# A change to a kernel

A Trainium2 kernel in raw Bass. Each change is traced through the code before it is run; then its result is given, and at the end why.

## The inputs

From the reference program:

~~~python
kernel_name = 'mk_gnn_preln_d4_gnn_r64_c2c470'
~~~

The reference program's inputs, by name, type and shape:

~~~text
x: float32 [100000, 128]
src: int32 [25000]
dst: int32 [25000]
edge_attr_3: float32 [25000, 3]
edge_attr_32: float32 [25000, 32]
edge_weight: float32 [25000]
L0_gnn_We: float32 [3, 32, 128]
L0_gnn_be: float32 [3, 128]
L0_gnn_W1: float32 [3, 128, 128]
L0_gnn_b1: float32 [3, 128]
L0_gnn_W2: float32 [3, 128, 128]
L0_gnn_b2: float32 [3, 128]
L0_gnn_gamma: float32 [3, 128]
L0_gnn_beta: float32 [3, 128]
L2_gnn_Wq: float32 [128, 128]
L2_gnn_Wk: float32 [128, 128]
L2_gnn_Wv: float32 [128, 128]
L2_gnn_We: float32 [3, 4]
L2_gnn_Wo: float32 [128, 128]
L2_gnn_bo: float32 [128]
L2_gnn_Wm: float32 [256, 128]
L2_gnn_bm: float32 [128]
L3_gnn_W1: float32 [128, 128]
L3_gnn_b1: float32 [128]
L3_gnn_W2: float32 [128, 128]
L3_gnn_b2: float32 [128]
~~~

## The kernel

This version passes the check below. Parts that the changes do not touch are left out, as marked.

~~~python
import concourse.bass as bass
from concourse import mybir
from contextlib import ExitStack, contextmanager
F32 = mybir.dt.float32
BF16 = mybir.dt.bfloat16
I32 = mybir.dt.int32
ALU = mybir.AluOpType
ACT = mybir.ActivationFunctionType
AX = mybir.AxisListType
REDUCE_MAX = bass.bass_isa.ReduceOp.max
P = 128
N = 100000
E = 25000
CH = 512
U = 4
GRP = U * CH
HALF = GRP // 2
GD = -(-N // GRP)
NP = GD * GRP
GE = -(-E // HALF)
EP = GE * HALF
ET = EP // P
ZR = EP
# ... lines 24 to 35 left out
        self.eng, self.sem, self.per, self.k, self.base = eng, sem, per, 0, 0
# ... lines 37 to 44 left out
def groups(eng, n, start=0, written=None, ended=0):
    written = start + 1 if written is None else written
# ... lines 47 to 54 left out
def reuse(eng, sem, n):
    if not isinstance(n, int) or n > 0:
        eng.wait_ge(sem, n)
def apart(eng, passed):
    eng.sem_inc(passed, 1)
# ... lines 60 to 63 left out
def build(nc, ctx, A, out):
# ... lines 65 to 69 left out
    def sem(name):
        own_sems.append(nc.alloc_semaphore(name))
        return own_sems[-1]
# ... lines 73 to 79 left out
    bank = [ctx.enter_context(nc.psum_tensor(f"psum{i}", [P, U, CH], F32)) for i in range(2)]
# ... lines 81 to 88 left out
    ze, he = dram("ze", [P, GE * GRP], F32), dram("he", [P, GE * GRP], F32)
    xe = dram("xe", [GE * GRP, P], F32)
    agg = [dram(f"agg{i}", [EP + P, P], F32) for i in range(2)]
# ... lines 92 to 99 left out
    def tiles(ap, row, n):
        return ap[bass.ds(row, n * P), :].rearrange("(t p) f -> p t f", p=P)
    ident = keep("ident", [P, P])
# ... lines 103 to 107 left out
    wm = keep("wm", [P, 2, P])
# ... lines 109 to 111 left out
    wg1, wg2 = keep("wg1", [P, P]), keep("wg2", [P, P])
    gcols = keep("gcols", [P, 3])
    b2_row = keep("b2_row", [P, P])
    w_om = keep("w_om", [P, P])
    c_row = keep("c_row", [P, U, P])
    c_parts = keep("c_parts", [P, U, P], BF16)
    three = keep("three", [P, P], BF16)
    tenth = keep("tenth", [P, P])
    row0 = keep("row0", [P, P])
    big0 = keep("big0", [P, P], BF16)
    eps = keep("eps", [P, 1])
    src_i, gdst_i, put_i, src_e, dst_e, num_i = (
        keep(n, [P, ET], I32) for n in ("src_i", "gdst_i", "put_i", "src_e", "dst_e", "num_i"))
# ... lines 125 to 128 left out
    passed = ctx.enter_context(nc.semaphore("passed"))
# ... lines 130 to 134 left out
        part = tmp("part", [1, 3, P], BF16)
        left = tmp("left", [1, 2, P])
        split = sem("c_split")
        loaded, zeroed, made, turned, did = (sem("c_" + n) for n in ("loaded", "zeroed", "made", "turned", "did"))
# ... lines 139 to 155 left out
        def _(sp):
            sp.wait_ge(zeroed, 1)
            with nc.allow_non_contiguous_dma(reason="biases as columns, once"):
                for to, of in loads:
                    sp.dma_start(to, of).then_inc(loaded, 16)
            sp.wait_ge(loaded, 16 * len(loads))
        @block.gpsimd
        def _(pool):
            pool.memset(w_e[:, :, :], 0.0).then_inc(zeroed, 1)
            pool.memset(ident[:, :], 0.0).then_inc(made, 1)
            pool.wait_ge(made, 1)
            pool.affine_select(out=ident[:, :], in_=ident[:, :], compare_op=ALU.not_equal, fill=1.0,
                               base=0, pattern=[[-1, P]], channel_multiplier=1).then_inc(made, 1)
# ... lines 169 to 210 left out
        def _(pe):
            pe.wait_ge(loaded, 16 * len(loads))
            pe.wait_ge(made, 2)
            pe.transpose(bank[0][:, 0, 0:P], wo[:, :], ident[:, :]).then_inc(turned, 1)
            pe.matmul(bank[0][0:1, 2, 0:P], gcols[:, 2:3], wm[:, 1, :], start=True, stop=True).then_inc(turned, 1)
            pe.wait_ge(did, 15)
            pe.matmul(bank[0][:, 1, 0:P], wo_t[:, :], wm[:, 1, :], start=True, stop=True).then_inc(turned, 1)
# ... lines 218 to 233 left out
        l1, l2, l3, zeroed, did, turned, numbered, stored = (
            sem("i_" + n) for n in ("l1", "l2", "l3", "zeroed", "did", "turned", "numbered", "stored"))
# ... lines 236 to 238 left out
        def _(pool):
            pool.iota(num_i[:, :], pattern=[[P, ET]], base=0, channel_multiplier=1).then_inc(numbered, 1)
# ... lines 241 to 297 left out
        def _(pe):
            pe.wait_ge(did, 4)
            for s in range(2):
                for a, v in enumerate((nearf[:, s, 0, :], nearf[:, s, 1, :], last[:, s, :])):
                    pe.transpose(bank[0][:, s, a * RT:(a + 1) * RT], v, ident[0:RT, 0:RT]).then_inc(turned, 1)
# ... lines 303 to 307 left out
        kept = tmp("kept", [P, HALF], BF16)
        ones = tmp("ones", [P, CH])
        run = tmp("run", [P, 2, CH])
        carry = tmp("carry", [P, 1])
        loaded, loadk, did, turned, moved, counted, picked, stored = (
            sem("e_" + n) for n in ("loaded", "loadk", "did", "turned", "moved", "counted", "picked", "stored"))
        at_i = tmp("at_i", [P, 2, 8], I32)
        num = tmp("num", [P, 2, 8], I32)
        slot = sem("t_slot")
        put = [sem(f"t_put{r}") for r in range(2)]
# ... lines 318 to 333 left out
            def _(i):
                for r in range(2):
                    scatter(i, i * 2 + r, r)
# ... lines 337 to 388 left out
        def _(act):
            def body(i, tail):
                for c in range(2):
                    act.wait_ge(turned, 2 * i + c + 1)
                    act.wait_ge(stored, 16 * i)
                    act.activation(attr_out[:, c * CH:(c + 1) * CH], bank[0][0:EA + EB, c, :],
                                   ACT.Copy).then_inc(moved, 1)
            each(act, body)
# ... lines 397 to 428 left out
        loaded, did, turned, stored = (sem("t_" + n) for n in ("loaded", "did", "turned", "stored"))
# ... lines 430 to 432 left out
        def _(sp):
            sp.dma_start(mrow[:, :].rearrange("p (h j) -> p h j", j=8),
                         table.rearrange("(h p j) a -> p h (j a)", p=P, j=8)).then_inc(loaded, 16)
            sp.wait_ge(did, 2 + 7)
            sp.dma_start(dense_mask.rearrange("(k r) p -> r k p", k=7), mask_t[0:MT, :, :]).then_inc(stored, 16)
            sp.wait_ge(stored, 16)
        @block.vector
        def _(dve):
            dve.wait_ge(loaded, 16)
            dve.tensor_copy(mrowf[:, :], mrow[:, :]).then_inc(did, 1)
            dve.wait_ge(did, 1)
            dve.tensor_scalar(mrowf[:, :], mrowf[:, :], float(ZR), None, ALU.not_equal).then_inc(did, 1)
            dve.wait_ge(did, 2)
            for k in range(7):
                dve.wait_ge(turned, k + 1)
                dve.tensor_copy(mask_t[0:MT, k, :], bank[k // 4][0:MT, k % 4, 0:P]).then_inc(did, 1)
        @block.tensor
        def _(pe):
            pe.wait_ge(did, 2)
            for k in range(7):
                pe.transpose(bank[k // 4][0:MT, k % 4, 0:P], mrowf[:, k * MT:(k + 1) * MT],
                             ident[:, :]).then_inc(turned, 1)
# ... lines 455 to 469 left out
    def ln_apply(dve, steps, out_, x_, mv, n, normed, each=4):
        steps.did(dve.reciprocal(mv[:, 4, 0:n], mv[:, 3, 0:n]))
        steps.sync()
        for t in range(n):
            r = dve.tensor_scalar(out_[:, t, :], x_[:, t, :], mv[:, 0, t:t + 1], mv[:, 4, t:t + 1],
                                  ALU.add, ALU.mult)
            if t % each == each - 1:
                r.then_inc(normed, 1)
    LN_STEPS = 14
    def first(dense):
        G = GD if dense else GE
        tag = "fd_" if dense else "fe_"
        with stage() as ph:
            def tmp(name, shape, dt=F32):
                return ph.enter_context(nc.sbuf_tensor(tag + name, shape, dt))
# ... lines 485 to 524 left out
            if dense:
                @block.gpsimd
                def _(pool):
                    def gather(g, k):
# ... lines 529 to 536 left out
                        for t in range(8 * k, 8 * k + 8):
                            pool.indirect_dma_start(rows[:, t, :], None, x[:, :],
                                                    bass.IndirectOffsetOnAxis(ap=at_i[:, t:t + 1], axis=0),
                                                    bounds_check=N - 1, oob_is_err=False).then_inc(got[k], 16)
# ... lines 541 to 549 left out
                    def _(g):
# ... lines 551 to 557 left out
                        for t in range(8):
                            pool.indirect_dma_start(found[:, t:t + 1], None, table[:, :],
                                                    bass.IndirectOffsetOnAxis(ap=at_i[:, 8 + t:9 + t], axis=0),
                                                    bounds_check=N - 1, oob_is_err=False).then_inc(looked, 16)
# ... lines 562 to 566 left out
            def _(dve):
                steps = Steps(dve, own, 2 * LN_STEPS)
                def normalise(g):
# ... lines 570 to 580 left out
                    def _(g):
                        normalise(g)
# ... lines 583 to 586 left out
                def _(g):
                    normalise(g)
                    z_out(dve, g - 1, mm2, stored_z, z, zst, z_ready, z_stat, z_kept, 0)
                z_out(dve, G - 1, mm2, stored_z, z, zst, z_ready, z_stat, z_kept, 0)
            @block.scalar
            def _(act):
                def load(g, tail=False):
                    for k in range(2):
                        reuse(act, normed, 4 * g + 2 * k - 2)
                        if not dense:
                            act.dma_start(xin[:, 8 * k:8 * k + 8, :],
                                          tiles(xe, g * GRP + k * HALF, 8)).then_inc(loaded[k], 16)
                        elif tail and k:
                            act.dma_start(xin[0:TAIL_P, 8:16, :].rearrange("p j f -> p (j f)"),
                                         x_tail(x)).then_inc(loaded[k], 16)
                        else:
                            act.dma_start(xin[:, 8 * k:8 * k + 8, :].rearrange("p j f -> p (j f)"),
                                         x_half(x, 2 * g + k)).then_inc(loaded[k], 16)
                    if not dense:
                        return
                    act.wait_ge(mm1, 4 * g)
                    act.dma_start(mask[0:1, :], dense_mask[bass.ds(g * 16, 16), :]
                                 .rearrange("(a j) p -> a (j p)", a=1)).then_inc(loaded_m, 16)
                if dense:
                    act.wait_ge(mzero, 1)
                load(0)
                @groups(act, G, ended=2)
                def _(g):
                    static = isinstance(g, int)
# ... lines 616 to 630 stand in the diff
                @groups(pe, G)
                def _(g):
                    for c in range(U):
                        pe.wait_ge(normed, 4 * g + c + 1)
                        reuse(pe, h_ready, 4 * g + c - 3)
                        for j in range(4):
                            t = pe.transpose(bank[0][:, c, j * P:(j + 1) * P], xn[:, 4 * c + j, :], ident[:, :])
                        t.then_inc(turned, 1)
                    if dense:
                        products(pe, g, 0, h, h_ready, z_ready, mask, loaded_m, (0, 1, 2, 3), hid, hid_ready, mm1, mm2)
    def products(pe, g, l, h, h_ready, z_free, mask, loaded_m, masked, hid, hid_ready, mm1, mm2):
        for c in range(U):
# ... lines 643 to 649 left out
            m.then_inc(mm1, 1)
        for c in range(U):
            pe.wait_ge(hid_ready, 4 * g + c + 1)
            pe.matmul(bank[1][:, c, :], w2[:, l, :], hid[:, c, :], start=True, stop=True).then_inc(mm2, 1)
    def hidden(act, g, l, mm1, mm2, hid, hid_ready):
        for c in range(U):
            act.wait_ge(mm1, 4 * g + c + 1)
            reuse(act, mm2, 4 * g + c - 3)
            act.activation(hid[:, c, :], bank[1][:, c, :], ACT.Relu, bias=b1[:, l:l + 1]).then_inc(hid_ready, 1)
    def z_out(dve, g, mm2, stored_z, z, zst, z_ready, z_stat, z_kept, edge):
        with_stats = 2 if edge else U
        for c in range(U):
            dve.wait_ge(mm2, 4 * g + c + 1)
            dve.wait_ge(stored_z[c // 2], 16 * g)
            if c < with_stats:
                if c == 0:
                    dve.wait_ge(z_kept, g)
                dve.bn_stats(zst[:, c, :], bank[1][:, c, :]).then_inc(z_stat, 1)
            dve.tensor_copy(z[:, c, :], bank[1][:, c, :]).then_inc(z_ready, 1)
# ... lines 669 to 674 stand in the diff
        bn = l > 0
        zt, ht = (zd, hd) if dense else (ze, he)
        with stage() as ph:
            def tmp(name, shape, dt=F32):
                return ph.enter_context(nc.sbuf_tensor(tag + name, shape, dt))
            def sm(name):
                return sem(tag + name)
            hin = tmp("hin", [P, U, CH])
            hid, z, zst = tmp("hid", [P, U, CH]), tmp("z", [P, U, CH]), tmp("zst", [P, U, 6])
            mask = tmp("mask", [P, GRP], BF16)
            loaded_h = [sm(f"loaded_h{k}") for k in range(2)]
            stored_z = [sm(f"stored_z{k}") for k in range(2)]
            loaded_m, mm1, hid_ready, mm2, z_ready, z_stat, z_kept, mzero, x_ready = (
                sm(n) for n in ("loaded_m", "mm1", "hid", "mm2", "z", "zstat", "zkept", "mzero", "x"))
# ... lines 689 to 693 left out
            if not dense:
                sums, summed = tmp("sums", [P, 16, P]), tmp("summed", [P, U, CH])
                at_i = tmp("at_i", [P, 8], I32)
                slot, turned = sm("slot"), sm("turned")
                got = [sm(f"got{k}") for k in range(3)]
# ... lines 699 to 701 left out
            if lookup:
                at_i, found = tmp("at_i", [P, 8], I32), tmp("found", [P, 8], I32)
                slot, looked, took = (sm(n) for n in ("slot", "looked", "took"))
# ... lines 705 to 707 left out
            def _(sp):
                def store(g):
                    for k in range(2 if bn else 0):
                        sp.wait_ge(h_ready, 4 * g + 2 * k + 2)
                        sp.dma_start(ht[:, bass.ds(g * GRP + k * HALF, HALF)],
                                     hout[:, 2 * k:2 * k + 2, :].rearrange("p c n -> p (c n)")).then_inc(stored_h[k], 16)
                    for k in range(2):
                        sp.wait_ge(z_ready, 4 * g + 2 * k + 2)
                        sp.dma_start(zt[:, bass.ds(g * GRP + k * HALF, HALF)],
                                     z[:, 2 * k:2 * k + 2, :].rearrange("p c n -> p (c n)")).then_inc(stored_z[k], 16)
                with sp.Fori(0, G) as g:
                    store(g)
                for k in range(2):
                    if bn:
                        sp.wait_ge(stored_h[k], 16 * G)
                    sp.wait_ge(stored_z[k], 16 * G)
            if not dense:
                @block.gpsimd
# ... lines 726 to 741 stand in the diff
                    def keep_found(g):
                        pool.wait_ge(looked, 128 * g + 128)
                        pool.tensor_copy(dst_e[:, bass.ds(g * 8, 8)], found[:, :]).then_inc(took, 1)
                    @groups(pool, GE)
                    def _(g):
                        if not (isinstance(g, int) and g == 0):
                            keep_found(g - 1)
                        pool.tensor_copy(at_i[:, :], gdst_i[:, bass.ds(g * 8, 8)]).then_inc(slot, 1)
                        pool.wait_ge(slot, g + 1)
                        pool.wait_ge(took, g)
                        apart(pool, passed)
                        for t in range(8):
                            pool.indirect_dma_start(found[:, t:t + 1], None, table[:, :],
                                                    bass.IndirectOffsetOnAxis(ap=at_i[:, t:t + 1], axis=0),
                                                    bounds_check=N - 1, oob_is_err=False).then_inc(looked, 16)
                    keep_found(GE - 1)
            @block.scalar
            def _(act):
                def load(g):
# ... lines 761 to 813 left out
                def _(g):
                    combine(g)
                    z_out(dve, g - 1, mm2, stored_z, z, zst, z_ready, z_stat, z_kept, not dense)
# ... lines 817 to 829 left out
    def messages(l):
        bn = l > 0
        tag = f"m{l}_"
        with stage() as ph:
            def tmp(name, shape, dt=F32):
                return ph.enter_context(nc.sbuf_tensor(tag + name, shape, dt))
# ... lines 836 to 949 left out
            own, root = sem(tag + "own"), sem(tag + "root")
            block = ph.enter_context(nc.Block())
            @block.scalar
            def _(act):
                act.wait_ge(own, 9)
                act.activation(v[:, 7:8], v[:, 6:7], ACT.Sqrt, bias=eps[:, :]).then_inc(root, 1)
# ... lines 956 to 979 left out
    def leave():
        tag = "v_"
        with stage() as ph:
            def tmp(name, shape, dt=F32):
                return ph.enter_context(nc.sbuf_tensor(tag + name, shape, dt))
# ... lines 985 to 988 left out
                sem(tag + n) for n in ("own", "var", "sd", "normed", "unit", "h3", "turned", "x1", "turned_h",
                                       "h", "stored_h"))
# ... lines 991 to 1079 left out
    def mean(r):
        tag = f"a{r}_"
        of, to = agg[(r + 1) % 2], agg[r % 2]
        last_one = r == 2
        with stage() as ph:
            def tmp(name, shape, dt=F32):
                return ph.enter_context(nc.sbuf_tensor(tag + name, shape, dt))
            h = tmp("h", [P, 2, CH])
            kept = tmp("kept", [P, 2, CH], BF16)
            run, rows = tmp("run", [P, 2, CH]), tmp("rows", [P, 8, P])
            carry = tmp("carry", [P, 1])
            h_ready, loaded_k, scanned, carried, turned, row_ready, stored = (
                sem(tag + n) for n in ("h", "loaded_k", "scanned", "carried", "turned", "row", "stored"))
            if r:
                sums, at_i = tmp("sums", [P, 8, P]), tmp("at_i", [P, 8], I32)
                slot, turned_s, got = sem(tag + "slot"), sem(tag + "turned_s"), [sem(f"{tag}got{k}") for k in range(2)]
            if last_one:
                x1, x2 = tmp("x1", [P, 8, P]), tmp("x2", [P, 8, P])
                loaded_x, x_ready, stored_x = (sem(tag + n) for n in ("loaded_x", "x", "stored_x"))
# ... lines 1099 to 1101 left out
            def _(sp):
                def load(g):
# ... lines 1104 to 1108 left out
                    sp.dma_start(kept[:, :, :].rearrange("p c n -> p (c n)"), keep_line[bass.ds(g * 8, 8), :]
                                 .rearrange("(a t) p -> a (t p)", a=1).to_broadcast([P, HALF])).then_inc(loaded_k, 16)
                    if last_one:
                        sp.wait_ge(x_ready, 2 * g)
                        sp.dma_start(x1[:, :, :], tiles(xe, g * GRP, 8)).then_inc(loaded_x, 16)
                def store(g):
                    sp.wait_ge(row_ready, 2 * g + 2)
                    sp.dma_start(tiles(to, g * HALF, 8), rows[:, :, :]).then_inc(stored, 16)
                    if last_one:
                        sp.wait_ge(x_ready, 2 * g + 2)
                        sp.dma_start(tiles(x2d, g * HALF, 8), x2[:, :, :]).then_inc(stored_x, 16)
                load(0)
                with sp.Fori(0, GE - 1) as g:
                    load(g + 1)
                    store(g)
                store(GE - 1)
                sp.wait_ge(stored, 16 * GE)
                if last_one:
                    sp.wait_ge(stored_x, 16 * GE)
            if r:
                @block.gpsimd
# ... lines 1130 to 1145 stand in the diff
                    def _(g):
                        for c in range(2):
                            act.wait_ge(turned_s, 2 * g + c + 1)
                            reuse(act, scanned, 2 * g + c - 1)
                            act.activation(h[:, c, :], bank[0][:, c, :], ACT.Copy).then_inc(h_ready, 1)
            @block.vector
            def _(dve):
                dve.memset(carry[:, :], 0.0).then_inc(carried, 1)
                @groups(dve, GE)
                def _(g):
                    dve.wait_ge(loaded_k, 16 * g + 16)
                    for c in range(2):
                        dve.wait_ge(h_ready, 2 * g + c + 1 if r else 16 * g + 16)
                        reuse(dve, turned, 2 * g + c - 1)
                        scan(dve, g, c, run, kept, h, carry, scanned, carried)
# ... lines 1161 to 1189 left out
    def logits():
        tag = "q_"
        with stage() as ph:
            def tmp(name, shape, dt=F32):
                return ph.enter_context(nc.sbuf_tensor(tag + name, shape, dt))
            got_rows = tmp("got_rows", [P, 16, P])
            x1, x2, xn = tmp("x1", [P, 8, P]), tmp("x2", [P, 8, P]), tmp("xn", [P, 16, P])
            st = [tmp(f"st{k}", [P, 8, 6]) for k in range(2)]
            mv = [tmp(f"mv{k}", [P, 5, 8]) for k in range(2)]
            at_i = tmp("at_i", [P, 16], I32)
# ... lines 1200 to 1206 left out
                sem(tag + n) for n in ("own", "var", "sd", "normed", "slot", "x2", "turned", "h", "loaded_x", "loaded_a",
                                       "stored_v", "stored_l", "mm_q", "q", "mm_k", "mm_v", "v", "qk", "mm_l", "raw",
                                       "lr", "peaked", "zeroed", "topped"))
            got, stored_x, stored_h = ([sem(f"{tag}{n}{k}") for k in range(2)] for n in ("got", "stored_x", "stored_h"))
# ... lines 1211 to 1232 left out
            def start(g):
                return isinstance(g, int) and g == 0
            @block.sync
            def _(sp):
                def load_x(g):
                    sp.wait_ge(x2_ready, 2 * g)
                    sp.dma_start(x1[:, :, :], tiles(xe, g * GRP + HALF, 8)).then_inc(loaded_x, 16)
# ... lines 1240 to 1308 left out
                def normalise(g, k):
                    dve.wait_ge(sd_ready, 2 * g + k + 1)
                    reuse(dve, turned, 4 * g + 2 * k - 2)
                    ln_apply(dve, steps, xn[:, 8 * k:8 * k + 8, :], got_rows[:, 0:8, :] if k == 0 else x2, mv[k],
                             8, normed)
# ... lines 1314 to 1422 left out
            def _(act):
                act.wait_ge(negated, 1)
                @groups(act, GE)
                def _(g):
                    for c in range(2):
                        act.wait_ge(loaded_l, 16 * g + 16)
                        reuse(act, ev_ready, 2 * g + c - 1)
                        reuse(act, scannedx, 2 * g + c - 1)
                        act.activation(ex[:, c, :], lr[:, c, :], ACT.Exp, bias=top[:, 1:2]).then_inc(ex_ready, 1)
# ... lines 1432 to 1476 left out
    def finish():
        tag = "f_"
        with stage() as ph:
# ... lines 1480 to 1488 left out
                sem(tag + n) for n in ("own", "var1", "sd1", "var3", "sd3", "normed", "unit", "mm_x", "x1", "turned", "h",
                                       "mixed", "x3", "x3b", "hn", "res", "scaled", "b2"))
# ... lines 1491 to 1493 left out
            def flat(t, c):
                return t[:, 4 * c:4 * c + 4, :].rearrange("p t f -> p (t f)")
# ... lines 1496 to 1512 left out
            def _(pool):
                pool.wait_ge(b2_ready, 1)
                @groups(pool, GD)
                def _(g):
                    for c in range(U):
                        pool.wait_ge(x3_ready, 4 * g + c + 1)
                        reuse(pool, res_ready, 4 * g + c - 3)
                        apart(pool, passed)
                        pool.tensor_tensor(x3b[:, 4 * c:4 * c + 4, :], x3[:, 4 * c:4 * c + 4, :],
                                           b2r[:, :, :].to_broadcast([P, 4, P]), ALU.add).then_inc(x3b_ready, 1)
# ... lines 1523 to 1593 left out
                def result(g):
                    for c in range(U):
                        dve.wait_ge(hn_ready, 4 * g + c + 1)
                        dve.wait_ge(x3b_ready, 4 * g + c + 1)
                        reuse(dve, stored[c // 2], 16 * g)
                        dve.tensor_tensor(flat(res, c), flat(x3b, c), flat(hn, c), ALU.add).then_inc(res_ready, 1)
# ... lines 1600 to 1628 left out
            def _(pe):
                @groups(pe, GD)
                def _(g):
# ... lines 1632 to 1642 left out
                    def turn(c):
                        pe.wait_ge(normed, 4 * g + c + 1)
                        reuse(pe, x3_ready, 4 * g + c - 3)
                        for j in range(4):
                            t = pe.transpose(bank[1][:, c, j * P:(j + 1) * P], xn[:, 4 * c + j, :], ident[:, :])
                        t.then_inc(turned, 1)
                    def mix(c):
                        pe.wait_ge(h_ready, 4 * g + c + 1)
                        pe.matmul(bank[1][:, c, :], three[:, :], c_parts[:, :, :].rearrange("p a f -> p (a f)"),
                                  start=True, stop=False)
                        for j in range(4):
                            m = pe.matmul(bank[1][:, c, j * P:(j + 1) * P], h[:, c, j * P:(j + 1) * P], wm[:, 0, :],
                                          start=False, stop=j == 3)
                        m.then_inc(mixed, 1)
                    turn(0)
                    for c in range(1, U):
                        turn(c)
                        mix(c - 1)
                    mix(U - 1)
    def last_layers():
        tag = "z_"
        with stage() as ph:
            def tmp(name, shape, dt=F32):
                return ph.enter_context(nc.sbuf_tensor(tag + name, shape, dt))
            sums, xin, x3 = tmp("sums", [P, 16, P]), tmp("xin", [P, 16, P]), tmp("x3", [P, 16, P])
            hin, agg_t = tmp("hin", [P, U, CH]), tmp("agg_t", [P, U, CH])
            xn, hs, m1, m2, run, hid = (tmp(n, [P, 2, CH]) for n in ("xn", "hs", "m1", "m2", "run", "hid"))
            hn, part, res = tmp("hn", [P, 8, P]), tmp("part", [P, 8, P]), tmp("res", [P, 8, P])
            weight, kept, carry = tmp("weight", [P, 2, CH]), tmp("kept", [P, 2, CH], BF16), tmp("carry", [P, 1])
# ... lines 1672 to 1735 stand in the diff
                                 edge_w[:, bass.ds(g * HALF, cols_w)].to_broadcast([P, cols_w])).then_inc(loaded_w, 16)
# ... lines 1737 to 1853 stand in the diff
        messages(l)
        if l:
            layer(l, True)
        layer(l, False)
        batch_norm(l)
    leave()
    for r in range(3):
# ... lines 1861 to 1884 left out
~~~

## The check

Each version is built for the chip and then run in the instruction-level simulator with its race detector on. The run must end, and the outputs must be finite and agree with the reference within bounds. A version can fail by a data race, a semaphore race, a deadlock, NaN or inf, wrong values, a read of memory that it has not written, or a refusal by the build. The simulator fills memory that was never written with NaN and refuses most reads of bytes that still belong to an earlier tile.

## Change 1, to the kernel above

~~~diff
--- before.py
+++ after.py
@@ -616,15 +616,17 @@
                     for k in range(2):
                         act.wait_ge(var_ready, 2 * g + k + 1)
                         ln_root(act, mv[k], 8, sd_ready)
+                    if not dense and not (static and g == G - 1):
+                        load(g + 1)
                     for c in range(U):
                         act.wait_ge(turned, 4 * g + c + 1)
                         act.wait_ge(stored_h[c // 2], 16 * g)
                         if dense:
                             reuse(act, mm1, 4 * g + c - 3)
                         act.activation(h[:, c, :], bank[0][:, c, :], ACT.Relu).then_inc(h_ready, 1)
-                    if not (static and g == G - 1):
-                        load(g + 1, tail=static and g == G - 2)
                     if dense:
+                        if not (static and g == G - 1):
+                            load(g + 1, tail=static and g == G - 2)
                         hidden(act, g, 0, mm1, mm2, hid, hid_ready)
             @block.tensor
             def _(pe):
@@ -669,6 +671,17 @@
         dve.wait_ge(z_stat, with_stats * (g + 1))
         to = (stat_all[:, bass.ds(GD * U + g * 2, 2), :] if edge else stat_all[:, bass.ds(g * U, U), :])
         dve.tensor_scalar(to, zst[:, 0:with_stats, :], 1.0, None, ALU.mult).then_inc(z_kept, 1)
+    def gather_sums(pool, g, of, sums, at_i, slot, got, turned, per):
+        for k in range(2):
+            pool.wait_ge(got[k], 64 * g)
+            pool.tensor_copy(at_i[:, 4 * k:4 * k + 4], src_e[:, bass.ds(g * 8 + 4 * k, 4)]).then_inc(slot, 1)
+            pool.wait_ge(slot, 2 * g + k + 1)
+            reuse(pool, turned, per * g + k - 1)
+            apart(pool, passed)
+            for t in range(4 * k, 4 * k + 4):
+                pool.indirect_dma_start(sums[:, t, :], None, of[:, :],
+                                        bass.IndirectOffsetOnAxis(ap=at_i[:, t:t + 1], axis=0),
+                                        bounds_check=ZR, oob_is_err=False).then_inc(got[k], 16)
     def layer(l, dense):
         G = GD if dense else GE
         tag = f"l{l}{'d' if dense else 'e'}_"
@@ -726,16 +739,7 @@
                 def _(pool):
                     @groups(pool, G)
                     def _(g):
-                        pool.wait_ge(got[1], 64 * g)
-                        pool.wait_ge(got[2], 64 * g)
-                        pool.tensor_copy(at_i[:, :], src_e[:, bass.ds(g * 8, 8)]).then_inc(slot, 1)
-                        pool.wait_ge(slot, g + 1)
-                        pool.wait_ge(turned, 4 * g)
-                        apart(pool, passed)
-                        for t in range(8):
-                            pool.indirect_dma_start(sums[:, 8 + t, :], None, agg[0][:, :],
-                                                    bass.IndirectOffsetOnAxis(ap=at_i[:, t:t + 1], axis=0),
-                                                    bounds_check=ZR, oob_is_err=False).then_inc(got[1 + t // 4], 16)
+                        gather_sums(pool, g, agg[0], sums[:, 8:16, :], at_i, slot, got[1:], turned, U)
             if lookup:
                 @block.gpsimd
                 def _(pool):
@@ -1130,16 +1134,7 @@
                 def _(pool):
                     @groups(pool, GE)
                     def _(g):
-                        pool.wait_ge(got[0], 64 * g)
-                        pool.wait_ge(got[1], 64 * g)
-                        pool.tensor_copy(at_i[:, :], src_e[:, bass.ds(g * 8, 8)]).then_inc(slot, 1)
-                        pool.wait_ge(slot, g + 1)
-                        pool.wait_ge(turned_s, 2 * g)
-                        apart(pool, passed)
-                        for t in range(8):
-                            pool.indirect_dma_start(sums[:, t, :], None, of[:, :],
-                                                    bass.IndirectOffsetOnAxis(ap=at_i[:, t:t + 1], axis=0),
-                                                    bounds_check=ZR, oob_is_err=False).then_inc(got[t // 4], 16)
+                        gather_sums(pool, g, of, sums, at_i, slot, got, turned_s, 2)
                 @block.scalar
                 def _(act):
                     @groups(act, GE)
@@ -1672,64 +1667,66 @@
             st = [tmp(f"st{k}", [P, 8, 6]) for k in range(2)]
             mv = [tmp(f"mv{k}", [P, 5, 8]) for k in range(2)]
             at_i, to_i = tmp("at_i", [P, 8], I32), tmp("to_i", [P, 8], I32)
-            (own, var_ready, sd_ready, normed, slot, got_d, loaded_h, loaded_x, loaded_w, loaded_k, turned, t_ready, mixed,
+            (own, var_ready, sd_ready, normed, slot, got_d, loaded_w, loaded_k, turned, t_ready, mixed,
              x3_ready, applied, turned_s, hs_ready, mm1, m1_ready, m2_ready, scanned, carried, mm2, hid_ready, turned_o,
              part_ready, res_ready, put, slot_put) = (
-                sem(tag + n) for n in ("own", "var", "sd", "normed", "slot", "got_d", "loaded_h", "loaded_x", "loaded_w",
+                sem(tag + n) for n in ("own", "var", "sd", "normed", "slot", "got_d", "loaded_w",
                                        "loaded_k", "turned", "t", "mixed", "x3", "applied", "turned_s", "hs", "mm1", "m1",
                                        "m2", "scanned", "carried", "mm2", "hid", "turned_o", "part", "res", "put",
                                        "slot_put"))
-            got = [sem(f"{tag}got{k}") for k in range(2)]
+            got, loaded_h, loaded_x = ([sem(f"{tag}{n}{k}") for k in range(2)] for n in ("got", "loaded_h", "loaded_x"))
             block = ph.enter_context(nc.Block())
             def flat(t, c):
                 return t[:, 4 * c:4 * c + 4, :].rearrange("p t f -> p (t f)")
+            def start(g):
+                return isinstance(g, int) and g == 0
+            def end(g):
+                return isinstance(g, int) and g == GE - 1
             @block.gpsimd
             def _(pool):
                 def gather(g):
-                    pool.wait_ge(got[0], 64 * g)
-                    pool.wait_ge(got[1], 64 * g)
-                    pool.tensor_copy(at_i[:, :], src_e[:, bass.ds(g * 8, 8)]).then_inc(slot, 1)
-                    pool.wait_ge(slot, g + 1)
-                    pool.wait_ge(turned, 4 * g)
-                    apart(pool, passed)
-                    for t in range(8):
-                        pool.indirect_dma_start(sums[:, 8 + t, :], None, agg[1][:, :],
-                                                bass.IndirectOffsetOnAxis(ap=at_i[:, t:t + 1], axis=0),
-                                                bounds_check=ZR, oob_is_err=False).then_inc(got[t // 4], 16)
+                    gather_sums(pool, g, agg[1], sums[:, 8:16, :], at_i, slot, got, turned, U)
                 def scatter(g):
                     pool.wait_ge(put, 128 * g)
                     pool.tensor_copy(to_i[:, :], put_i[:, bass.ds(g * 8, 8)]).then_inc(slot_put, 1)
                     pool.wait_ge(slot_put, g + 1)
-                    pool.wait_ge(res_ready, 2 * g + 2)
-                    apart(pool, passed)
-                    for t in range(8):
-                        pool.indirect_dma_start(out[:, :], bass.IndirectOffsetOnAxis(ap=to_i[:, t:t + 1], axis=0),
-                                                res[:, t, :], None, bounds_check=N - 1, oob_is_err=False).then_inc(put, 16)
+                    for c in range(2):
+                        pool.wait_ge(res_ready, 2 * g + c + 1)
+                        apart(pool, passed)
+                        for t in range(4 * c, 4 * c + 4):
+                            pool.indirect_dma_start(out[:, :], bass.IndirectOffsetOnAxis(ap=to_i[:, t:t + 1], axis=0),
+                                                    res[:, t, :], None, bounds_check=N - 1,
+                                                    oob_is_err=False).then_inc(put, 16)
                 gather(0)
-                @groups(pool, GE - 1)
-                def _(g):
-                    gather(g + 1)
-                    scatter(g)
-                pool.wait_ge(put, 128 * (GE - 1))
-                pool.tensor_copy(to_i[:, :], put_i[:, (GE - 1) * 8:GE * 8]).then_inc(slot_put, 1)
-                pool.wait_ge(slot_put, GE)
-                pool.wait_ge(res_ready, 2 * GE)
-                for t in range(8):
-                    pool.indirect_dma_start(out[:, :], bass.IndirectOffsetOnAxis(ap=to_i[:, t:t + 1], axis=0),
-                                            res[:, t, :], None, bounds_check=N - 1, oob_is_err=False).then_inc(put, 16)
+                @groups(pool, GE, written=2, ended=1)
+                def _(g):
+                    if not end(g):
+                        gather(g + 1)
+                    if not start(g):
+                        scatter(g - 1)
+                scatter(GE - 1)
                 pool.wait_ge(put, 128 * GE)
             @block.sync
             def _(sp):
                 edge_w = A["edge_weight"].rearrange("(a n) -> a n", a=1)
-                def load(g, cols_w=HALF):
-                    sp.wait_ge(turned, 4 * g)
+                def load_x(g, k):
+                    reuse(sp, mixed, 4 * g + 2 * k - 2)
+                    sp.dma_start(hin[:, 2 * k:2 * k + 2, :].rearrange("p c n -> p (c n)"),
+                                 he[:, bass.ds(g * GRP + k * HALF, HALF)]).then_inc(loaded_h[k], 16)
+                    reuse(sp, x3_ready, 4 * g + 2 * k - 2)
+                    sp.dma_start(xin[:, 8 * k:8 * k + 8, :], tiles(xe, g * GRP + k * HALF, 8)).then_inc(loaded_x[k], 16)
+                def load_sums(g):
+                    reuse(sp, turned, 4 * g - 2)
                     sp.dma_start(sums[:, 0:8, :], tiles(agg[1], g * HALF, 8)).then_inc(got_d, 16)
-                    sp.wait_ge(mixed, 4 * g)
-                    sp.dma_start(hin[:, :, :].rearrange("p c n -> p (c n)"),
-                                 he[:, bass.ds(g * GRP, GRP)]).then_inc(loaded_h, 16)
-                    sp.wait_ge(x3_ready, 4 * g)
-                    for k in range(2):
-                        sp.dma_start(xin[:, 8 * k:8 * k + 8, :], tiles(xe, g * GRP + k * HALF, 8)).then_inc(loaded_x, 16)
+                load_sums(0)
+                load_x(0, 0)
+                load_x(0, 1)
+                @groups(sp, GE, ended=1)
+                def _(g):
+                    if not end(g):
+                        load_sums(g + 1)
+                        load_x(g + 1, 0)
+                    cols_w = E - (GE - 1) * HALF if end(g) else HALF
                     sp.wait_ge(m2_ready, 2 * g)
                     apart(sp, passed)
                     sp.dma_start(weight[:, :, :].rearrange("p c n -> p (c n)")[:, 0:cols_w],
@@ -1737,117 +1734,173 @@
                     sp.wait_ge(scanned, 2 * g)
                     sp.dma_start(kept[:, :, :].rearrange("p c n -> p (c n)"), keep_line[bass.ds(g * 8, 8), :]
                                  .rearrange("(a t) p -> a (t p)", a=1).to_broadcast([P, HALF])).then_inc(loaded_k, 16)
-                @groups(sp, GE - 1)
-                def _(g):
-                    load(g)
-                load(GE - 1, E - (GE - 1) * HALF)
+                    if not end(g):
+                        load_x(g + 1, 1)
             @block.scalar
             def _(act):
-                @groups(act, GE)
-                def _(g):
-                    for c in range(U):
-                        act.wait_ge(turned, 4 * g + c + 1)
-                        reuse(act, mixed, 4 * g + c - 3)
-                        act.activation(agg_t[:, c, :], bank[0][:, c, :], ACT.Copy).then_inc(t_ready, 1)
+                def sums_t(g, c):
+                    act.wait_ge(turned, 4 * g + c + 1)
+                    reuse(act, mixed, 4 * g + c - 3)
+                    act.activation(agg_t[:, c, :], bank[0][:, c % 2, :], ACT.Copy).then_inc(t_ready, 1)
+                def first_relu(g, c):
+                    act.wait_ge(mm1, 2 * g + c + 1)
+                    reuse(act, m2_ready, 2 * g + c - 1)
+                    act.activation(m1[:, c, :], bank[1][:, 1, :], ACT.Relu, bias=gcols[:, 0:1]).then_inc(m1_ready, 1)
+                def second_relu(g, c):
+                    act.wait_ge(mm2, 2 * g + c + 1)
+                    reuse(act, turned_o, 2 * g + c - 1)
+                    act.activation(hid[:, c, :], bank[1][:, 2, :], ACT.Relu, bias=gcols[:, 1:2]).then_inc(hid_ready, 1)
+                def sources(g, c):
+                    act.wait_ge(turned_s, 2 * g + c + 1)
+                    reuse(act, mm1, 2 * g + c - 1)
+                    act.activation(hs[:, c, :], bank[0][:, c, :], ACT.Relu).then_inc(hs_ready, 1)
+                @groups(act, GE, written=2)
+                def _(g):
+                    sums_t(g, 0)
+                    sums_t(g, 1)
+                    for c in range(2):
+                        if not start(g):
+                            first_relu(g - 1, c)
+                        sums_t(g, 2 + c)
                     for k in range(2):
                         act.wait_ge(var_ready, 2 * g + k + 1)
                         ln_root(act, mv[k], 8, sd_ready)
                     for c in range(2):
-                        act.wait_ge(turned_s, 2 * g + c + 1)
-                        reuse(act, mm1, 2 * g + c - 1)
-                        act.activation(hs[:, c, :], bank[0][:, c, :], ACT.Relu).then_inc(hs_ready, 1)
-                    for c in range(2):
-                        act.wait_ge(mm1, 2 * g + c + 1)
-                        reuse(act, m2_ready, 2 * g + c - 1)
-                        act.activation(m1[:, c, :], bank[0][:, 2 + c, :], ACT.Relu, bias=gcols[:, 0:1]).then_inc(m1_ready, 1)
-                    for c in range(2):
-                        act.wait_ge(mm2, 2 * g + c + 1)
-                        reuse(act, turned_o, 2 * g + c - 1)
-                        act.activation(hid[:, c, :], bank[0][:, c, :], ACT.Relu, bias=gcols[:, 1:2]).then_inc(hid_ready, 1)
+                        if not start(g):
+                            second_relu(g - 1, c)
+                        sources(g, c)
+                for c in range(2):
+                    first_relu(GE - 1, c)
+                for c in range(2):
+                    second_relu(GE - 1, c)
             @block.vector
             def _(dve):
                 steps = Steps(dve, own, 2 * LN_STEPS)
                 dve.memset(carry[:, :], 0.0).then_inc(carried, 1)
-                @groups(dve, GE)
+                def third(g, c):
+                    dve.wait_ge(mixed, 4 * g + c + 1)
+                    dve.wait_ge(loaded_x[c // 2], 16 * g + 16)
+                    dve.wait_ge(part_ready if c < 2 else normed, 2 * g)
+                    dve.scalar_tensor_tensor(flat(x3, c), bank[0][:, 2 + c % 2, :], 0.0, flat(xin, c), ALU.max,
+                                             ALU.add).then_inc(x3_ready, 1)
+                def weigh(g, c):
+                    dve.wait_ge(m1_ready, 2 * g + c + 1)
+                    dve.wait_ge(loaded_w, 16 * g + 16)
+                    reuse(dve, scanned, 2 * g + c - 1)
+                    dve.tensor_tensor(m2[:, c, :], m1[:, c, :], weight[:, c, :], ALU.mult).then_inc(m2_ready, 1)
+                def sum_up(g):
+                    dve.wait_ge(loaded_k, 16 * g + 16)
+                    dve.wait_ge(mm2, 2 * g)
+                    for c in range(2):
+                        dve.wait_ge(m2_ready, 2 * g + c + 1)
+                        scan(dve, g, c, run, kept, m2, carry, scanned, carried)
+                def result(g):
+                    for c in range(2):
+                        dve.wait_ge(turned_o, 2 * g + c + 1)
+                        dve.wait_ge(part_ready, 2 * g + c + 1)
+                        dve.wait_ge(put, 128 * g)
+                        dve.tensor_tensor(flat(res, c), flat(part, c), bank[1][:, 3 * c, :], ALU.add).then_inc(res_ready, 1)
+                def normalise(g, k):
+                    dve.wait_ge(sd_ready, 2 * g + k + 1)
+                    if k:
+                        dve.wait_ge(turned_s, 2 * g)
+                        ln_apply(dve, steps, xn[:, :, :].rearrange("p c (t f) -> p (c t) f", f=P), x3[:, 8:16, :],
+                                 mv[k], 8, normed)
+                    else:
+                        ln_apply(dve, steps, hn, x3[:, 0:8, :], mv[k], 8, applied)
+                @groups(dve, GE, written=2)
                 def _(g):
                     steps.at(g)
-                    for c in range(U):
-                        dve.wait_ge(mixed, 4 * g + c + 1)
-                        dve.wait_ge(loaded_x, 32 * g + 32)
-                        dve.scalar_tensor_tensor(flat(x3, c), bank[1][:, c, :], 0.0, flat(xin, c), ALU.max,
-                                                 ALU.add).then_inc(x3_ready, 1)
-                    for k in range(2):
-                        dve.wait_ge(x3_ready, 4 * g + 2 * k + 2)
-                        ln_sums(dve, steps, x3[:, 8 * k:8 * k + 8, :], st[k], mv[k], 8, var_ready)
-                    for k in (1, 0):
-                        dve.wait_ge(sd_ready, 2 * g + k + 1)
-                        if k:
-                            dve.wait_ge(turned_s, 2 * g)
-                            ln_apply(dve, steps, xn[:, :, :].rearrange("p c (t f) -> p (c t) f", f=P), x3[:, 8:16, :],
-                                     mv[k], 8, normed)
-                        else:
-                            ln_apply(dve, steps, hn, x3[:, 0:8, :], mv[k], 8, applied)
+                    for c in range(2):
+                        if not start(g):
+                            weigh(g - 1, c)
+                        third(g, c)
+                    dve.wait_ge(x3_ready, 4 * g + 2)
+                    ln_sums(dve, steps, x3[:, 0:8, :], st[0], mv[0], 8, var_ready)
+                    if not start(g):
+                        sum_up(g - 1)
+                    third(g, 2)
+                    third(g, 3)
+                    dve.wait_ge(x3_ready, 4 * g + 4)
+                    ln_sums(dve, steps, x3[:, 8:16, :], st[1], mv[1], 8, var_ready)
+                    normalise(g, 1)
+                    normalise(g, 0)
+                    if not start(g):
+                        result(g - 1)
                     for c in range(2):
                         dve.wait_ge(applied, 2 * g + c + 1)
                         reuse(dve, res_ready, 2 * g + c - 1)
                         dve.scalar_tensor_tensor(flat(part, c), flat(hn, c), 0.0, flat(x3, c), ALU.max,
                                                  ALU.add).then_inc(part_ready, 1)
-                    for c in range(2):
-                        dve.wait_ge(m1_ready, 2 * g + c + 1)
-                        dve.wait_ge(loaded_w, 16 * g + 16)
-                        reuse(dve, scanned, 2 * g + c - 1)
-                        dve.tensor_tensor(m2[:, c, :], m1[:, c, :], weight[:, c, :], ALU.mult).then_inc(m2_ready, 1)
-                    dve.wait_ge(loaded_k, 16 * g + 16)
-                    dve.wait_ge(mm2, 2 * g)
-                    for c in range(2):
-                        dve.wait_ge(m2_ready, 2 * g + c + 1)
-                        scan(dve, g, c, run, kept, m2, carry, scanned, carried)
-                    for c in range(2):
-                        dve.wait_ge(turned_o, 2 * g + c + 1)
-                        dve.wait_ge(part_ready, 2 * g + c + 1)
-                        dve.wait_ge(put, 128 * g)
-                        dve.tensor_tensor(flat(res, c), flat(part, c), bank[1][:, c, :], ALU.add).then_inc(res_ready, 1)
+                for c in range(2):
+                    weigh(GE - 1, c)
+                sum_up(GE - 1)
+                result(GE - 1)
             @block.tensor
             def _(pe):
-                @groups(pe, GE)
-                def _(g):
-                    for c in range(U):
-                        if c < 2:
-                            pe.wait_ge(got_d, 16 * g + 16)
-                        else:
-                            pe.wait_ge(got[c - 2], 64 * g + 64)
-                        pe.wait_ge(hid_ready, 2 * g)
-                        for j in range(4):
-                            t = pe.transpose(bank[0][:, c, j * P:(j + 1) * P], sums[:, 4 * c + j, :], ident[:, :])
-                        t.then_inc(turned, 1)
-                    for c in range(U):
-                        pe.wait_ge(loaded_h, 16 * g + 16)
-                        pe.wait_ge(t_ready, 4 * g + c + 1)
-                        pe.wait_ge(res_ready, 2 * g)
-                        pe.matmul(bank[1][:, c, :], row0[:, :], c_row[:, :, :].rearrange("p a f -> p (a f)"),
-                                  start=True, stop=False)
-                        for j in range(4):
-                            s = slice(j * P, (j + 1) * P)
-                            pe.matmul(bank[1][:, c, s], hin[:, c, s], wm[:, 0, :], start=False, stop=False)
-                            m = pe.matmul(bank[1][:, c, s], agg_t[:, c, s], w_om[:, :], start=False, stop=j == 3)
-                        m.then_inc(mixed, 1)
-                    for c in range(2):
-                        pe.wait_ge(normed, 2 * g + c + 1)
-                        for j in range(4):
-                            t = pe.transpose(bank[0][:, c, j * P:(j + 1) * P], xn[:, c, j * P:(j + 1) * P], ident[:, :])
-                        t.then_inc(turned_s, 1)
-                    for c in range(2):
-                        pe.wait_ge(hs_ready, 2 * g + c + 1)
-                        pe.matmul(bank[0][:, 2 + c, :], wg1[:, :], hs[:, c, :], start=True, stop=True).then_inc(mm1, 1)
-                    for c in range(2):
-                        pe.wait_ge(scanned, 2 * g + c + 1)
-                        pe.matmul(bank[0][:, c, :], wg2[:, :], run[:, c, :], start=True, stop=True).then_inc(mm2, 1)
-                    for c in range(2):
-                        pe.wait_ge(hid_ready, 2 * g + c + 1)
-                        pe.wait_ge(x3_ready, 4 * g + 4)
-                        for j in range(4):
-                            t = pe.transpose(bank[1][:, c, j * P:(j + 1) * P], hid[:, c, j * P:(j + 1) * P], ident[:, :])
-                        t.then_inc(turned_o, 1)
+                def turn(g, c):
+                    if c < 2:
+                        pe.wait_ge(got_d, 16 * g + 16)
+                        pe.wait_ge(hs_ready, 2 * g)
+                    else:
+                        pe.wait_ge(got[c - 2], 64 * g + 64)
+                        pe.wait_ge(t_ready, 4 * g + c - 1)
+                    for j in range(4):
+                        t = pe.transpose(bank[0][:, c % 2, j * P:(j + 1) * P], sums[:, 4 * c + j, :], ident[:, :])
+                    t.then_inc(turned, 1)
+                def mix(g, c):
+                    b = bank[0][:, 2 + c % 2, :]
+                    reuse(pe, x3_ready, 4 * g + c - 1)
+                    pe.matmul(b, three[:, :], c_parts[:, :, :].rearrange("p a f -> p (a f)"), start=True, stop=False)
+                    pe.wait_ge(loaded_h[c // 2], 16 * g + 16)
+                    pe.wait_ge(t_ready, 4 * g + c + 1)
+                    for j in range(4):
+                        s = slice(j * P, (j + 1) * P)
+                        pe.matmul(b[:, s], hin[:, c, s], wm[:, 0, :], start=False, stop=False)
+                        m = pe.matmul(b[:, s], agg_t[:, c, s], w_om[:, :], start=False, stop=j == 3)
+                    m.then_inc(mixed, 1)
+                def turn_sources(g, c):
+                    pe.wait_ge(normed, 2 * g + c + 1)
+                    pe.wait_ge(t_ready, 4 * g + 4)
+                    for j in range(4):
+                        t = pe.transpose(bank[0][:, c, j * P:(j + 1) * P], xn[:, c, j * P:(j + 1) * P], ident[:, :])
+                    t.then_inc(turned_s, 1)
+                def first_product(g, c):
+                    pe.wait_ge(hs_ready, 2 * g + c + 1)
+                    reuse(pe, m1_ready, 2 * g + c)
+                    pe.matmul(bank[1][:, 1, :], wg1[:, :], hs[:, c, :], start=True, stop=True).then_inc(mm1, 1)
+                def second_product(g, c):
+                    pe.wait_ge(scanned, 2 * g + c + 1)
+                    reuse(pe, hid_ready, 2 * g + c)
+                    pe.matmul(bank[1][:, 2, :], wg2[:, :], run[:, c, :], start=True, stop=True).then_inc(mm2, 1)
+                def turn_out(g, c):
+                    pe.wait_ge(hid_ready, 2 * g + c + 1)
+                    reuse(pe, res_ready, 2 * g + c - 1)
+                    for j in range(4):
+                        t = pe.transpose(bank[1][:, 3 * c, j * P:(j + 1) * P], hid[:, c, j * P:(j + 1) * P], ident[:, :])
+                    t.then_inc(turned_o, 1)
+                @groups(pe, GE, written=2)
+                def _(g):
+                    turn(g, 0)
+                    turn(g, 1)
+                    for c in range(2):
+                        if not start(g):
+                            first_product(g - 1, c)
+                        mix(g, c)
+                        turn(g, 2 + c)
+                    mix(g, 2)
+                    mix(g, 3)
+                    for c in range(2):
+                        if not start(g):
+                            second_product(g - 1, c)
+                        turn_sources(g, c)
+                    for c in range(0 if start(g) else 2):
+                        turn_out(g - 1, c)
+                for c in range(2):
+                    first_product(GE - 1, c)
+                for c in range(2):
+                    second_product(GE - 1, c)
+                    turn_out(GE - 1, c)
     first(True)
     first(False)
     for l in range(LAYERS):
~~~

### Trace

1. Hunks in order.
- `first`, ScalarE: for edges, `load(g + 1)` moves ahead of the Relu loop. Touches `xin`, `normed`, `loaded[k]`. The dense branch keeps its place.
- New `gather_sums`: gathers 4+4 rows per group. Touches `at_i`, `slot`, `got[k]`, `turned`.
- `layer` and `mean`, Pool: both call it, with `per` = U and 2.
- `last_layers` semaphores: `loaded_h` and `loaded_x` become pairs.
- `last_layers` Pool and SP: scatter in halves, loads moved ahead, `end(g)` chosen in Python.
- `last_layers` ScalarE, VectorE, PE: second half of group g-1 runs inside trip g. bank[0] 0,1 hold turns and sources; bank[0] 2,3 mix; bank[1] 1 `mm1`, 2 `mm2`, 0 and 3 output turns. `row0`/`c_row` become `three`/`c_parts`.

2. Can the early `load(g + 1)` in `first` hang? It waits `normed` at 4g+2 and 4g+4. These come from VectorE's `normalise(g)`, whose `sd_ready` ScalarE has already supplied in this trip through `ln_root`. PE's `turned` for g waits `h_ready` 4g+c-3, at most 4g, all from earlier trips. VectorE's wait inside `normalise` is left out; a wait for freeing `xn` needs only `turned` of g-1. With g=0: `normed` 2 and 4. Last: g=24 is static through `ended=2` and loads nothing. Nothing printed makes it wait for this trip's `h_ready`.

3. `gather_sums`, GE = 25. Half k rewrites `at_i` columns 4k..4k+3 after `got[k]` reaches 64g, so all four earlier gathers of that half have landed; the full count is what the Trainium skill's DMA page requires. `slot` gains 2 per group, and 2g+k+1 is the exact count at each copy. With U: rows 8..11 of group g-1 are read by the third turn, count 4(g-1)+3 = 4g-1 = `per * g + k - 1` for k=0; k=1 gives 4g. With `per`=2: 2g-1 and 2g. For g=0, -1 and 0 are skipped by `reuse`. `layer`'s and `mean`'s PE loops are left out; their turn order is taken from the semaphore names. `got[1:]` matches the old `got[1 + t // 4]`. `apart` is called more often now.

4. Does `groups` give static numbers where the code needs them? `written=2` makes 0 and 1 static, so g-1=0 is an int and `reuse` can skip -1 and 0. `ended=1` makes 24 static for `end(g)`. The body of `groups` is left out; its default `start + 1` and `first`'s test `static and g == G - 2` under `ended=2` agree with this reading.

5. PE against PSUM, trip g.
- `turn(g,0)` and `turn(g,1)` overwrite bank[0] 0,1, last read by `sources(g-1, ·)`; `hs_ready` 2g covers both.
- `turn(g,2)` waits `t_ready` 4g+1 and `turn(g,3)` 4g+2, the reads of slots 0 and 1.
- `turn_sources` waits `t_ready` 4g+4.
- `mix(g,c)` on slot 2+c%2 waits `x3_ready` 4g+c-1: c=0 asks for third(g-1,2), count 4(g-1)+3; c=2 asks for third(g,0). Exact.
- `first_product(g,c)` has one slot and waits `m1_ready` 2g+c, every earlier read. `second_product` does likewise with `hid_ready`.
- `turn_out(g,c)` waits `res_ready` 2g+c-1, which is result(g-1,c).
Every pair is in separate 2 KiB banks or ordered, so no collision.

6. SBUF reuse. `agg_t[c]`: `mixed` 4g+c-3 = mix(g-1,c). `m1[c]`: `m2_ready` 2g+c-1. `m2[c]`: `scanned` 2g+c-1. `run`: `mm2` 2g before `sum_up(g)`. `hid[c]`: `turned_o` 2g+c-1. `hs[c]`: `mm1` 2g+c-1. `x3[0:8]` of g-1 is last read by `part`; `third(g,0)` waits `part_ready` 2g. `x3[8:16]` is last read by `ln_apply` for `xn`; `third(g,2)` waits `normed` 2g. `hn` is rewritten after that same `part_ready`. `part(g)` waits `res_ready` 2g+c-1, which is result(g-1,c), the reader. `xn` waits `turned_s` 2g. All match.

7. SP loads. `load_sums(g+1)` waits `turned` 4g+2, the two turns of rows 0..7. `load_x(g+1,0)` waits `mixed` and `x3_ready` 4g+2; k=1 waits 4g+4. Each semaphore has one load in flight, since the previous one was consumed before the next is issued; the old shared `loaded_x` count is gone. `weight` for g waits `m2_ready` 2g, `kept` waits `scanned` 2g. At g=24, `cols_w` = 25000-24576 = 424, and the remaining columns hold trip 23's weights.

8. Deadlock, middle trip g=5, engine by engine.
- SP trip 5 wants third(5,1). VectorE gives it after weigh(4,1), which needs `loaded_w` 80, issued in SP trip 4 after `m2_ready` 8 (weigh(3), VectorE trip 4).
- sum_up(4) in VectorE trip 5 needs `loaded_k` 80, issued in SP trip 4 after `scanned` 8 (sum_up(3), VectorE trip 4).
- third(5,2) needs load_x(5,1), at the end of SP trip 4, after `x3_ready` 20. Closed.
- PE: first_product(4,1) needs first_relu(4,0), which ScalarE runs after sums_t(5,0) and (5,1), already turned. turn(5,3) then feeds sums_t(5,3).
- ln_root needs `var_ready` 12; VectorE reaches it after sum_up(4) and third(5,3). mix(5,3) waits `x3_ready` 22, from third(5,1).
- second_product(4,0) needs `scanned` 9, done. turn_sources(5,0) needs `normed` 11, given before `result(4)`. second_product(4,1) needs second_relu(4,0), first in ScalarE's last loop. turn_out(4) follows; then result(4) and part(5).
- Pool trip 5: gather(6) needs `turned` 23 and 24, given without any scatter of trip 5. scatter(4) waits result(4), which waits `put` 512 from scatter(3) in Pool trip 4.
No cycle.

9. Ends. g=0: all products and results of g-1 are skipped, and turn_out has `range(0)`. After the loop PE runs first_product(24,·), second_product(24,0), turn_out(24,0), second_product(24,1), turn_out(24,1). VectorE's weigh, sum_up and result, and ScalarE's two Relu pairs, come in a compatible order. `scatter(24)` waits `put` 3072 and `res_ready` 49, 50. `res` is rewritten only after `put` 128g, all eight scatters.

10. Is the new constant legal and equal? `c_parts[:, :, :]` is [P, 512] BF16 with BF16 `three`, opening the bank with start=True; float32 matmuls then add column slices with start=False. `finish`'s `mix` uses exactly this pair with `wm[:, 0, :]`. The bits are set on all 512 columns by the opener, so later slices accumulate, as the skill's PSUM page describes. Whether `c_parts` equals row 0 of `c_row` is in left-out setup lines; `part = tmp("part", [1, 3, P], BF16)`, `left` and `c_split` indicate a three-part split of one row.

11. LN step counts: each trip still makes two `ln_sums` and two `ln_apply`, so `2 * LN_STEPS` holds in the new order. `mv[1]` is rewritten after `normed` 2g, `mv[0]` after `applied` was waited for. VectorE operands keep one PSUM input each.

12. Forecast: a pass. The riskiest new access is mix sharing bank[0] 2,3 between c and c+2; `reuse(pe, x3_ready, 4 * g + c - 1)` closes it. Residual doubt lies in `apart`, `groups`, the left-out PE loops and the contents of `c_parts`.

Verdict before the run: it passes the check (chance of passing: 84 in 100).

### Result

The version passed the check.

## Why change 1 passed

A near version failed with a data race:

~~~text
RaceCondition: Single-core race (core 0)
WRITE(z_x3) without proper synchronization with prior op READ(z_x3) which is DVE instruction #14048, but this WRITE is only synchronized with DVE instructions through #14047.
Prior Instruction I-10350 : DVE TensorScalarPtr wait:S[z_applied]>=1 out=[dt.float32@z_part_set:[[1024, 128], [1, 512]]] in=[dt.float32@z_hn_set:[[1024, 128], [1, 512]], 0, dt.float32@z_x3_set:[[2048, 128], [1, 512]]] op0=AluOpType.max reverse0=False op1=AluOpType.add reverse1=False apply_transpose=False is_tensor_scalar_addr=False is_scalar_tensor_tensor=True is_tensor_tensor_scan=False negate_second_output=False  update:S[z_part]++1
[cut]
~~~

From that version to this one:

~~~diff
--- before.py
+++ after.py
@@ -1781,4 +1781,5 @@
                     dve.wait_ge(mixed, 4 * g + c + 1)
                     dve.wait_ge(loaded_x[c // 2], 16 * g + 16)
+                    dve.wait_ge(part_ready if c < 2 else normed, 2 * g)
                     dve.scalar_tensor_tensor(flat(x3, c), bank[0][:, 2 + c % 2, :], 0.0, flat(xin, c), ALU.max,
                                              ALU.add).then_inc(x3_ready, 1)
~~~

The change lets trip g of `last_layers` begin while the second half of g-1 is unfinished. The place that broke in the near version is `x3[0:8]`. `part` of g-1 reads it last on VectorE, and `third(g, 0)` and `third(g, 1)` overwrite it early in the next trip.

`third`'s other waits do not cover that read. `mixed` 4g+c+1 and the DMA count `loaded_x` reach back to VectorE only through counts such as `x3_ready` and `normed`, which rise before `part` of g-1 runs. The line `dve.wait_ge(part_ready if c < 2 else normed, 2 * g)` does. `part_ready` gains 2 per trip, so 2g means both reads of g-1 are complete. For c = 2, 3, `normed` 2g covers `ln_apply`'s reads of `x3[8:16]`.

The near version lacks exactly this line. Its message names the prior reader I-10350, waiting `S[z_applied]>=1` and updating `S[z_part]`: that is `part` at g = 0, c = 0. The WRITE to `z_x3` was ordered only through #14047, one short of #14048. The writer is not named, and is likely `third(1, 0)`.

The deciding rule comes from the message: program order on VectorE alone does not order the overwrite after the read, so a wait must.

On a chip. No chip run of this version is shown, and a pass in the simulator leaves that open.

The trace in hindsight. The forecast was right. Step 6 decided it: "third(g,0) waits `part_ready` 2g" and "`third(g,2)` waits `normed` 2g" are the two arms of the one line that the near version lacks. 

Step 12 ranked the `mix` slots as riskiest. That reuse is closed, but the near failure was at `x3`. Steps 2, 3, 4, 10 and 12 rested partly on left-out lines: `groups`, the VectorE wait inside `normalise` of `first`, the other PE loops, and the filling of `c_parts`. The pass settles those doubts for the check.

To carry over. When a loop is pipelined so that trip g starts before the tail of g-1 is done, find for each buffer the last reader in that tail, same-engine readers included. Check that a wait that shows that reader complete, such as one on that reader's own count, or, on the same engine, an explicit drain stands before the new writer.
